# A change to a kernel

A Trainium2 kernel in raw Bass. Each change is traced through the code before it is run; then its result is given, and at the end why.

## The inputs

From the reference program:

~~~python
kernel_name = 'mk_flamingo_gated_d2_seqx_r4_39e561'
~~~

The reference program's inputs, by name, type and shape:

~~~text
x: float32 [16, 112, 512]
ctx_2048: float32 [16, 375, 512]
g_xattn: float32 [2]
g_ffn: float32 [2]
L0_ffn_SU_ug: float32 [512]
L0_ffn_SU_dp: float32 [2048]
L0_ffn_Wscale_ug: float32 [4096]
L0_ffn_Wscale_dp: float32 [512]
L0_ffn_W_up: float32 [2048, 512]
L0_ffn_W_gate: float32 [2048, 512]
L0_ffn_W_down: float32 [512, 2048]
L1_xattn_Wq: float32 [512, 2048]
L1_xattn_Wk: float32 [512, 512]
L1_xattn_Wv: float32 [512, 512]
L1_xattn_Wo: float32 [2048, 512]
L1_xattn_q_norm_w: float32 [128]
L1_xattn_k_norm_w: float32 [128]
L1_ffn_Wa: float32 [512, 1536]
L1_ffn_Wp: float32 [512, 512]
L1_ffn_w_std: float32 [16]
L1_ffn_w_rec: float32 [16]
~~~

## The kernel

This version passes the check below. Parts that the changes do not touch are left out, as marked.

~~~python
from contextlib import ExitStack
import concourse.bass as bass
from concourse import mybir
F32 = mybir.dt.float32
F32R = mybir.dt.float32r
U8 = mybir.dt.uint8
ALU = mybir.AluOpType
ACT = mybir.ActivationFunctionType
AX = mybir.AxisListType
B, S, T, D = 16, 112, 375, 512
P = 128
DC = D // P
# ... lines 13 to 19 left out
INTER = 2048
# ... lines 21 to 44 left out
    def sem(self, name):
        self.semaphores.append(self.nc.alloc_semaphore(f"{self.phase}_{name}"))
        return self.semaphores[-1]
# ... lines 48 to 77 left out
def first_layer(nc, keep, io, bq):
    raw = bq["raw"]
    lead, tmp = CTX * KC * D, CTX * KC * D + STAGE_V + DC * TE
    with Memory(nc, "ab") as m:
# ... lines 82 to 93 left out
        for name in ("x_stored", "k_stored", "xr_stored", "xres_loaded"):
# ... lines 95 to 97 left out
def phase_a(nc, keep, io, ab):
    PAIRS = H // 2
    FINAL = PAIRS - 1
    STAGES = IC.bit_length() - 1
# ... lines 102 to 104 left out
    x_stored, k_stored, v_stored, xr_stored, xres_loaded = (ab[name] for name in ("x_stored", "k_stored", "v_stored", "xr_stored", "xres_loaded"))
    ctx = ab["lead"][0:KP, :, :].rearrange("p n (c d) -> p n c d", c=KC)
    with Memory(nc, "a") as m:
# ... lines 108 to 150 left out
        w_loaded = [[m.sem(f"w_loaded{n}_{h}") for h in range(2)] for n in range(2)]
        ctx_first = [m.sem(f"ctx_first{n}") for n in range(2)]
        w_hi, w_split, cleared = sems("w_hi", "w_split", "cleared")
        x_loaded = m.sem("x_loaded")
# ... lines 155 to 165 left out
        rsum_done, rgate_done, tmp_done, x_done = sems("rsum_done", "rgate_done", "tmp_done", "x_done")
# ... lines 167 to 198 left out
        def _(sp):
# ... lines 200 to 210 left out
            def load_x(b):
                if b:
                    sp.wait_ge(xn_done, b)
                sp.dma_start(xin[:, :], io["x"][b, :, :]).then_inc(x_loaded, 16)
            def load_residual(b):
                if b:
                    sp.wait_ge(x_stored, 16 * b)
                    sp.wait_ge(z_done, b)
                sp.dma_start(xres[:, :], io["x"][b, :, :]).then_inc(xres_loaded, 16)
            def load_weights(n):
                src = io["Wv" if n else "Wk"].rearrange("(c p) n -> p c n", p=P)
                for h in range(2):
                    chunks = slice(2 * h, 2 * h + 2)
                    sp.dma_start(w_raw[:, n, chunks, :], src[:, chunks, :]).then_inc(w_loaded[n][h], 16)
            def store_x(b):
                sp.wait_ge(x_done, b + 1)
                sp.dma_start(io["x1"][b, :, :], xres[:, :]).then_inc(x_stored, 16)
# ... lines 228 to 239 left out
            def store_job(b, n):
                number, kind, u = job(b, n)
                if kind == "ug":
                    sp.wait_ge(job_copied, number + 1)
                    sp.dma_start(io["wug"][u // 2, :, u % 2, :], ug_turned[:, u % 2, :]).then_inc(ug_stored[u % 2], 16)
                    if u + 2 < 2 * IC:
# ... lines 246 to 259 left out
            sp.wait_ge(x_loaded, 16)
# ... lines 261 to 276 left out
            def load_lead(c):
                sp.wait_ge(out_ready, G * (B - CTX + c) + G)
                for n in range(2):
                    sp.wait_ge(ug_stored[n], 16 * IC)
# ... lines 281 to 318 left out
        def _(pool):
# ... lines 320 to 337 left out
            def normalize(b):
                pool.wait_ge(x_scaled, b + 1)
                pool.wait_ge(q_turned, b)
                pool.tensor_scalar(xn[:, :], xin[:, :], x_mv[:, 0:1], x_rstd[:, :], ALU.subtract, ALU.mult).then_inc(xn_done, 1)
# ... lines 342 to 347 left out
            def residual(b):
                pool.wait_ge(xres_loaded, 16 * b + 16)
                pool.wait_ge(tmp_done, b + 1)
                pool.tensor_tensor(xres[:, :], tmp[:, :], xres[:, :], ALU.add).then_inc(x_done, 1)
# ... lines 352 to 356 left out
            def rotate_output(b):
# ... lines 358 to 360 left out
                pool.tensor_tensor(z[:, 0, :], z[:, 0, :], signs[:, :], ALU.mult).then_inc(z_summed, 1)
# ... lines 362 to 399 left out
        def _(act):
            def weights_hi(n):
                for h in range(2):
                    chunks = slice(2 * h, 2 * h + 2)
                    act.wait_ge(w_loaded[n][h], 16)
# ... lines 405 to 532 left out
        def _(dve):
# ... lines 534 to 540 left out
            def moments(b):
                dve.wait_ge(x_loaded, 16 * b + 16)
# ... lines 543 to 550 left out
            def query_lo(b):
                dve.wait_ge(q_hi, b + 1)
                dve.scalar_tensor_tensor(out=qT[1][:, b % 2, :, :], in0=outp[:, 0:DC * S].rearrange("p (g s) -> p g s", g=G),
                                         scalar=float(HD) ** -0.5, in1=f32(qT[0][:, b % 2, :, :]), op0=ALU.mult, op1=ALU.subtract).then_inc(q_split, 1)
# ... lines 555 to 569 left out
            def scale_keys(b, c):
                dve.wait_ge(rk_done, KC * b + c + 1)
                dve.wait_ge(kt_turned, KC * b + c + 1)
                dve.tensor_tensor(kn[:, :].rearrange("p (g d) -> p g d", g=G), keys[0:KP, :].rearrange("p (g d) -> p g d", g=G),
                                  rk[:, :].unsqueeze(2).broadcast_to([KP, G, P]), ALU.mult).then_inc(kn_done, 1)
            def reciprocals(b):
# ... lines 576 to 579 left out
                dve.tensor_scalar(rgate[:, :], rsum[:, :], keep["gates"][0:S, 0:1], None, ALU.mult).then_inc(rgate_done, 1)
            def gated(b):
                dve.wait_ge(back_turned, b + 1)
                dve.wait_ge(rgate_done, b + 1)
                if b:
                    dve.wait_ge(x_done, b)
                dve.tensor_tensor(tmp[:, :].rearrange("p (h d) -> p h d", h=H), outp[0:S, :].rearrange("p (h d) -> p h d", h=H),
                                  rgate[:, :].unsqueeze(2).broadcast_to([S, H, HD]), ALU.mult).then_inc(tmp_done, 1)
            def output_moments(b):
                dve.wait_ge(x_done, b + 1)
# ... lines 590 to 592 left out
            def normalize_output(b):
# ... lines 594 to 596 left out
                dve.tensor_scalar(z[:, 0, :], xres[:, :], keep["mv"][:, b, 0:1], keep["rstd"][:, b, :], ALU.subtract, ALU.mult).then_inc(z_done, 1)
            def rotated_lo(b):
                dve.wait_ge(xr_hi, b + 1)
                dve.scalar_tensor_tensor(out=xr[1][:, :, :], in0=values[:, 0:DC * S].rearrange("p (c s) -> p c s", c=DC),
                                         scalar=float(D) ** -0.5, in1=f32(xr[0][:, :, :]), op0=ALU.mult, op1=ALU.subtract).then_inc(xr_split, 1)
# ... lines 602 to 611 left out
            def key_weights():
                dve.wait_ge(qw_loaded, 32)
                dve.scalar_tensor_tensor(out=keep["qk_w"][:, :], in0=qw[:, 0:1], scalar=float(XHD) ** -0.5, in1=qw[:, 1:2],
                                         op0=ALU.mult, op1=ALU.mult).then_inc(qk_set, 1)
# ... lines 616 to 621 left out
            dve.tensor_scalar(xn[:, :], xin[:, :], x_mv[:, 0:1], x_rstd[:, :], ALU.subtract, ALU.mult).then_inc(xn_done, 1)
# ... lines 623 to 904 left out
IC = INTER // P
# ... lines 906 to 908 left out
def phase_b(nc, keep, io, ab, bq):
    TILES = (4, 4, 2, 4)
    LEAD = 2
    LATE = 4
    ORDER = {7: 0, 9: 1, 11: 2, 13: 3}
    NORMAL = 3 * IC + 4
    SPLIT = {3 * IC + 7: 0, 3 * IC + 8: 1, 3 * IC + 9: 2, 3 * IC + 10: 3}
# ... lines 916 to 920 left out
    GROUPS = len(TILES)
    WIDE = 4 * P
    STEPS = IC * GROUPS
    first_tile = [sum(TILES[:g]) for g in range(GROUPS + 1)]
    x1, x2 = (io[name].rearrange("b s d -> (b s) d").rearrange("(t p) d -> p t d", p=P) for name in ("x1", "x2"))
    xres, tmp, signs, z, zT, xr = (ab[name] for name in ("xres", "tmp", "signs", "z", "zT", "xr"))
    with Memory(nc, "b") as m:
        wug = m.sb("wug", [P, IC - CTX, 2, DC, P])
        wdn = m.sb("wdn", [P, IC - CTX, D])
        xT = [m.sb(f"xT_{n}", [P, DC, WIDE], F32R) for n in ("hi", "lo")]
        wu = [m.sb(f"wu_{n}", [P, 2, 2, DC, P], F32R) for n in ("hi", "lo")]
        wd = [m.sb(f"wd_{n}", [P, 2, D], F32R) for n in ("hi", "lo")]
        silu = m.sb("silu", [P, 2, WIDE])
        hidden = m.sb("hidden", [P, 2, WIDE])
        hT = [m.sb(f"hT_{n}", [P, 2, WIDE], F32R) for n in ("hi", "lo")]
        xio = m.sb("xio", [P, 4, D])
        down_scale = m.sb("down_scale", [P, D])
        down_signs = m.sb("down_signs", [P, IC])
        ug_scale = m.sb("ug_scale", [P, 2 * IC])
        swap = m.sb("swap", [P, H, R], U8)
        wa_raw = ab["stage"][:, 0:WIDTH]
        wa = ab["stage"][:, WIDTH:WIDTH + 2 * D]
        low = ab["stage"][:, WIDTH + 2 * D:WIDTH + 2 * D + 2 * H * R].rearrange("p (n h r) -> p n h r", n=2, h=H)
        head_raw, head_clip, head_scale, half = (
            ab["stage"][:, n:n + 2 * H].rearrange("p (n h) -> p n h", n=2) for n in range(WIDTH + 2 * D + 2 * H * R, WIDTH + 2 * D + 2 * H * R + 8 * H, 2 * H))
        next_x, next_n = bq["xin"][:, 0, :], bq["xn"][:, :]
        next_bn, next_mv, next_ve, next_rstd = (zT[:, a:b] for a, b in ((0, 6), (8, 10), (10, 11), (11, 12)))
        next_w = bq["raw"][:, :].rearrange("p (c n) -> p c n", c=DC)
        up = [m.ps(f"up{n}", [P, 512]) for n in range(2)]
        gate = [m.ps(f"gate{n}", [P, 512]) for n in range(2)]
# ... lines 951 to 957 stand in the diff
        scales_loaded, signed, scale_done = (m.sem(n) for n in ("scales_loaded", "signed", "scale_done"))
        wu_hi, wu_split, wd_hi, wd_split = m.sem("wu_hi"), m.sem("wu_split"), m.sem("wd_hi"), m.sem("wd_split")
        gu_ready, silu_done, h_done, h_hi, h_split = (m.sem(n) for n in ("gu_ready", "silu_done", "h_done", "h_hi", "h_split"))
        x1_done, x1_counted, x1_moments, x1_shifted, x1_scaled = (m.sem(n) for n in ("x1_done", "x1_counted", "x1_moments", "x1_shifted", "x1_scaled"))
        z_done, z_summed, z_turned, z_copied, z_rotated, xr_hi, xr_split = (
            m.sem(n) for n in ("z_done", "z_summed", "z_turned", "z_copied", "z_rotated", "xr_hi", "xr_split"))
        head_loaded, halved, clipped, head_scaled, swapped = (m.sem(n) for n in ("head_loaded", "halved", "clipped", "head_scaled", "swapped"))
        wa_loaded, wa_stored, low_done, wa_scaled, wa_placed, wa_done = (
            m.sem(n) for n in ("wa_loaded", "wa_stored", "low_done", "wa_scaled", "wa_placed", "wa_done"))
        block = m.block()
        def ug_chunk(c):
            if c < CTX:
                return ab["lead"][:, (B + c) % CTX, 0:2 * D].rearrange("p (n d k) -> p n d k", n=2, d=DC)
            return wug[:, c - CTX, :, :, :]
        def down_chunk(c):
            return ab["lead"][:, (B + c) % CTX, 2 * D:3 * D] if c < CTX else wdn[:, c - CTX, :]
        def turned(n, g):
            return xT[n][:, :, :] if g % 2 else ab["first"][:, n, :, :]
        def place(t):
            g, c = divmod(t, IC)
            return g, c, t % 2, TILES[g] * P
        @block.sync
        def _(sp):
            def load_weights(c):
                sp.dma_start(ug_chunk(c), io["wug"][c, :, :, :].rearrange("p n (d k) -> p n d k", d=DC)).then_inc(w_loaded[c], 16)
                sp.dma_start(down_chunk(c), io["wdn"][c, :, :]).then_inc(w_loaded[c], 16)
            def load_turned(g):
                if g >= 2:
                    sp.wait_ge(gu_ready, IC * (g - 1))
                sp.wait_ge(ab["xr_stored"], 32 * B if g == GROUPS - 1 else 32 * final)
                cols = slice(P * first_tile[g], P * first_tile[g + 1])
                for n in range(2):
                    sp.dma_start(f32(turned(n, g)[:, :, 0:TILES[g] * P]), io["xt"][n, :, :, cols]).then_inc(xt_loaded[g], 16)
            def load_x(g):
                if g:
                    sp.wait_ge(x_stored, 16 * first_tile[g])
                sp.wait_ge(ab["x_stored"], 16 * B if g == GROUPS - 1 else 16 * final)
                sp.dma_start(xio[:, 0:TILES[g], :], x1[:, first_tile[g]:first_tile[g + 1], :]).then_inc(x_loaded, 16)
# ... lines 996 to 998 left out
            def store(g):
                for k in range(TILES[g]):
                    t = first_tile[g] + k
                    sp.wait_ge(x_done, t + 1)
                    sp.dma_start(x2[:, t, :], xio[:, k, :]).then_inc(x_stored, 16)
# ... lines 1004 to 1006 left out
            sp.dma_start(down_scale[:, :], io["Wscale_dp"].rearrange("(a n) -> a n", a=1).broadcast_to([P, D])).then_inc(scales_loaded, 16)
            for c in range(LEAD, 4):
                load_weights(c)
            sp.wait_ge(x1_done, 1)
            sp.dma_start(io["x1"][final, :, :], xres[:, :]).then_inc(ab["x_stored"], 16)
            for c in range(4, IC):
# ... lines 1013 to 1027 left out
                    store_ordered(c - 1)
                sp.dma_start(wa_raw, io["Wa"].rearrange("(c p) n -> c p n", p=P)[c, :, :]).then_inc(wa_loaded, 16)
            sp.wait_ge(wa_done, 2 * DC)
            store_ordered(DC - 1)
            def load_next():
                sp.wait_ge(z_turned, 1)
                sp.wait_ge(x_stored, 16)
                sp.dma_start(next_x, x2[:, 0, :]).then_inc(next_loaded, 16)
                sp.wait_ge(wa_stored, 16 * DC)
                sp.wait_ge(wu_split, 3 * IC + CTX)
                sp.wait_ge(wd_split, 3 * IC + CTX)
                for n in range(G):
                    cols = slice(n * D, (n + 1) * D)
                    sp.dma_start(next_w[:, :, cols], io["Wq"].rearrange("(c p) n -> p c n", p=P)[:, :, cols]).then_inc(bq["wq_loaded"][n], 16)
            for g in range(GROUPS):
                if g + 2 < GROUPS:
                    load_turned(g + 2)
                if g + 1 == GROUPS:
                    load_next()
                store(g)
                if g + 1 < GROUPS:
# ... lines 1049 to 1060 stand in the diff
                source, target = (z[:, n, :].rearrange("p (a two n) -> p a two n", two=2, n=P << stage) for n in (stage, 1 - stage))
# ... lines 1062 to 1072 stand in the diff
            pool.tensor_tensor(next_rstd, next_ve, keep["neghalf"][:, 0:1], ALU.pow).then_inc(next_scaled, 1)
        @block.scalar
        def _(act):
            def weights_hi(t):
                g, c, p, width = place(t)
                if g == 0 and c >= LEAD:
                    act.wait_ge(w_loaded[c], 32)
                act.activation(wu[0][:, p, :, :, :], ug_chunk(c), ACT.Copy).then_inc(wu_hi, 1)
            for t in range(2):
                weights_hi(t)
            act.wait_ge(scales_loaded, 48)
            for t in range(STEPS):
                g, c, p, width = place(t)
                if t == LATE + 1:
                    act.wait_ge(z_turned, 1)
# ... lines 1088 to 1093 stand in the diff
                if t + 2 < STEPS:
                    weights_hi(t + 2)
                if t in SPLIT:
                    act.wait_ge(bq["wq_loaded"][0], 16)
                    act.wait_ge(gu_ready, 3 * IC)
                    act.activation(ab["first"][:, 0, SPLIT[t], :], next_w[:, SPLIT[t], 0:D], ACT.Copy).then_inc(next_hi, 1)
                if t == LATE + 1:
                    act.wait_ge(z_rotated, 1)
                    act.wait_ge(ab["xr_stored"], 32 * final)
                    act.activation(xr[0][:, :, :], up[LATE % 2][:, 0:DC * S].rearrange("p (c s) -> p c s", c=DC), ACT.Copy,
                                   scale=float(D) ** -0.5).then_inc(xr_hi, 1)
        @block.vector
        def _(dve):
            def weights_lo(t):
                g, c, p, width = place(t)
                dve.wait_ge(wu_hi, t + 1)
                dve.tensor_tensor(wu[1][:, p, :, :, :], ug_chunk(c), f32(wu[0][:, p, :, :, :]), ALU.subtract).then_inc(wu_split, 1)
            def clip_scales():
                dve.wait_ge(head_loaded, 32)
                dve.tensor_scalar(head_clip, head_raw, CLIP, None, ALU.max).then_inc(clipped, 1)
                dve.tensor_scalar(swap[:, :, :], head_raw[:, 1, :].unsqueeze(2).broadcast_to([P, H, R]), THRESHOLD, None, ALU.is_gt).then_inc(swapped, 1)
            def columns(n, width):
                return wa[:, n * D:(n + 1) * D].rearrange("p (h d) -> p h d", h=H)[:, :, width]
            def order_weights(c):
                dve.wait_ge(head_scaled, 1)
                dve.wait_ge(wa_loaded, 16 * c + 16)
                for n, first in enumerate((QL, KL)):
                    dve.tensor_tensor(low[:, n, :, :], wa_raw[:, first:first + H * R].rearrange("p (h r) -> p h r", h=H),
                                      head_scale[:, 1, :].unsqueeze(2).broadcast_to([P, H, R]), ALU.mult).then_inc(low_done, 1)
                if c:
                    dve.wait_ge(wa_stored, 16 * c)
                for n, first in enumerate((QS, KS)):
                    dve.tensor_tensor(columns(n, slice(0, DS)), wa_raw[:, first:first + H * DS].rearrange("p (h d) -> p h d", h=H),
                                      head_scale[:, 0, :].unsqueeze(2).broadcast_to([P, H, DS]), ALU.mult).then_inc(wa_scaled, 1)
# ... lines 1128 to 1138 left out
            dve.tensor_tensor(ug_scale[:, 0:IC], ug_scale[:, 0:IC], down_signs[:, :], ALU.mult).then_inc(signed, 1)
            dve.tensor_scalar(down_scale[:, :], down_scale[:, :], float(INTER) ** -0.5, keep["gates"][:, 2:3],
                              ALU.mult, ALU.mult).then_inc(scale_done, 1)
            dve.wait_ge(signed, 1)
            for t in range(STEPS):
                g, c, p, width = place(t)
                dve.wait_ge(silu_done, t + 1)
                dve.scalar_tensor_tensor(out=hidden[:, p, 0:width], in0=up[p][:, 0:width], scalar=ug_scale[:, c:c + 1],
                                         in1=silu[:, p, 0:width], op0=ALU.mult, op1=ALU.mult).then_inc(h_done, 1)
                dve.wait_ge(wd_hi, t + 1)
                dve.tensor_tensor(wd[1][:, p, :], down_chunk(c), f32(wd[0][:, p, :]), ALU.subtract).then_inc(wd_split, 1)
# ... lines 1150 to 1158 left out
                if t == 1:
                    dve.wait_ge(x1_scaled, 1)
                    dve.tensor_scalar(z[:, 0, :], xres[:, :], keep["mv"][:, final, 0:1], keep["rstd"][:, final, :],
                                      ALU.subtract, ALU.mult).then_inc(z_done, 1)
                if t == LATE + 1:
                    dve.wait_ge(xr_hi, 1)
                    dve.scalar_tensor_tensor(out=xr[1][:, :, :], in0=up[LATE % 2][:, 0:DC * S].rearrange("p (c s) -> p c s", c=DC),
                                             scalar=float(D) ** -0.5, in1=f32(xr[0][:, :, :]), op0=ALU.mult, op1=ALU.subtract).then_inc(xr_split, 1)
                if t == LATE + 2:
                    clip_scales()
                if t in ORDER:
                    order_weights(ORDER[t])
                if t == NORMAL:
                    dve.wait_ge(next_loaded, 16)
                    dve.bn_stats(next_bn, next_x).then_inc(next_counted, 1)
                    dve.wait_ge(next_counted, 1)
                    dve.bn_aggr(next_mv, next_bn).then_inc(next_moments, 1)
                if t == NORMAL + 1:
                    dve.wait_ge(next_scaled, 1)
                    dve.wait_ge(ab["x_stored"], 16 * B)
                    dve.tensor_scalar(next_n, next_x, next_mv[:, 0:1], next_rstd, ALU.subtract, ALU.mult)
                if t in SPLIT:
                    dve.wait_ge(next_hi, SPLIT[t] + 1)
# ... lines 1182 to 1193 stand in the diff
            def project(t):
                g, c, p, width = place(t)
                pe.wait_ge(wu_split, t + 1)
                if c == 0 and g:
                    pe.wait_ge(xt_loaded[g], 32)
                if t >= 2:
                    pe.wait_ge(h_done, t - 1)
                for n, out in ((1, gate[p]), (0, up[p])):
                    if t == LATE + 2 and n == 0:
                        pe.wait_ge(xr_split, 1)
                    for k, (s, r) in enumerate(PASSES):
                        for d in range(DC):
                            last = pe.matmul(out[:, 0:width], wu[s][:, p, n, d, :], turned(r, g)[:, d, 0:width],
                                             start=k == 0 and d == 0, stop=k == len(PASSES) - 1 and d == DC - 1)
                last.then_inc(gu_ready, 1)
            def reduce(t):
                g, c, p, width = place(t)
                pe.wait_ge(h_split, t + 1)
                pe.wait_ge(wd_split, t + 1)
                if c == 0 and g:
                    pe.wait_ge(x_done, first_tile[g])
                for b in range(TILES[g]):
                    for k, (s, r) in enumerate(PASSES):
                        last = pe.matmul(y[b][:, :], hT[s][:, p, b * P:(b + 1) * P], wd[r][:, p, :],
                                         start=c == 0 and k == 0, stop=c == IC - 1 and k == len(PASSES) - 1)
                    if c == IC - 1:
                        last.then_inc(y_ready, 1)
# ... lines 1221 to 1238 left out
def phase_c_queries(nc, keep, io, wo, bq, qd):
    TILES = B * S // P
# ... lines 1241 to 1244 left out
    with Memory(nc, "q") as m:
# ... lines 1246 to 1253 left out
        squares = qd["squares"]
# ... lines 1255 to 1257 left out
        qn = qd["qn"]
# ... lines 1259 to 1261 left out
        w_loaded = bq["wq_loaded"]
        w_hi, w_split, wo_hi, wo_split = (m.sem(n) for n in ("w_hi", "w_split", "wo_hi", "wo_split"))
        wo_loaded, wo_rest_loaded = [m.sem(f"wo_loaded{n}") for n in range(2)], m.sem("wo_rest_loaded")
        x_loaded = [m.sem(f"x_loaded{n}") for n in range(2)]
        q_stored = qd["q_stored"]
# ... lines 1267 to 1275 left out
        def _(sp):
            def load_x(b, p, half):
                sp.dma_start(xin[:, p, :], io["x2"].rearrange("b s d -> (b s) d").rearrange("(t p) d -> t p d", p=P)[b, :, :]).then_inc(x_loaded[p], 16)
            def head(cur):
                sp.wait_ge(bq["x2_stored"], 16 * TILES)
            def body(before, cur, after):
# ... lines 1282 to 1292 left out
                if cur and not after:
                    sp.wait_ge(q_stored[0], 16 + 16)
                    for t in range(RAW):
                        sp.dma_start(qd["q_raw"][:, t, :, :], io["q1"][:, HPG * t:HPG * t + HPG, 0:S]).then_inc(qd["q_loaded"][t], 16)
                        sp.dma_start(qd["k_raw"][:, t, :], io["k1"][0, :, t, :]).then_inc(qd["k_loaded"][t], 16)
                        sp.dma_start(qd["v_raw"][:, t, :, :], io["v1"][0, :, :, t * P:(t + 1) * P]).then_inc(qd["v_loaded"][t], 16)
                    sp.dma_start(wo_raw[:, TILES:H, :], wo_heads[:, TILES:H, :]).then_inc(wo_rest_loaded, 16)
# ... lines 1300 to 1303 left out
            batches(sp, head, body, TILES)
        @block.gpsimd
        def _(pool):
# ... lines 1307 to 1320 left out
            batches(pool, lambda cur: None, body, TILES)
        @block.scalar
        def _(act):
            act.sem_inc(q_copied, 2)
            act.sem_inc(w_hi, 1)
            def weights_hi(n):
                act.wait_ge(w_loaded[n], 16)
# ... lines 1328 to 1338 left out
            def body(before, cur, after):
                for n in range(G):
# ... lines 1341 to 1346 left out
                    if n == (SPLIT_WO if cur else 0) and before:
# ... lines 1348 to 1350 left out
                        if not cur:
                            act.wait_ge(wo_rest_loaded, 16)
                            act.activation(wo[0][:, TILES:H, :], wo_raw[:, TILES:H, :], ACT.Copy).then_inc(wo_hi, 1)
# ... lines 1354 to 1358 left out
            batches(act, head, body, TILES)
        @block.vector
        def _(dve):
# ... lines 1362 to 1365 left out
            dve.sem_inc(x_loaded[0], 16)
            for n in range(2):
                dve.sem_inc(q_stored[n], 16)
            def moments(b, p, half):
                dve.wait_ge(x_loaded[p], 16 * half + 16)
                dve.bn_stats(x_bn[:, p, :], xin[:, p, :]).then_inc(x_counted, 1)
                tile = b + 1
                if not isinstance(tile, int):
                    tile = dve.to_reg(tile)
                    dve.wait_ge(w_loaded[0], 16)
                dve.wait_ge(x_counted, tile)
                dve.bn_aggr(x_mv[:, p, :], x_bn[:, p, :]).then_inc(x_moments, 1)
            def normalize(b, p, half):
                dve.wait_ge(x_scaled, b + 1)
                dve.tensor_scalar(xn[:, :], xin[:, p, :], x_mv[:, p, 0:1], x_rstd[:, p:p + 1],
                                  ALU.subtract, ALU.mult).then_inc(xn_done, 1)
# ... lines 1382 to 1394 left out
            def scale(b, n):
# ... lines 1396 to 1398 left out
                dve.tensor_tensor(qn[:, n % 2, :].rearrange("p (h d) -> p h d", h=G), q_bank[n][:, :].rearrange("p (h d) -> p h d", h=G),
                                  rq[:, n % 2, :].unsqueeze(2).broadcast_to([P, G, XHD]), ALU.mult).then_inc(qn_done, 1)
            def body(before, cur, after):
                for n in range(G):
# ... lines 1403 to 1412 left out
                    if n == (SPLIT_WO if cur else 0) and before:
# ... lines 1414 to 1416 left out
                        if not cur:
                            dve.wait_ge(wo_hi, TILES + 1)
                            dve.tensor_tensor(wo[1][:, TILES:H, :], wo_raw[:, TILES:H, :], f32(wo[0][:, TILES:H, :]), ALU.subtract).then_inc(wo_split, 1)
                    if n == TURN_X and after:
                        x_lo(*after)
            batches(dve, head, body, TILES)
        @block.tensor
        def _(pe):
# ... lines 1425 to 1460 left out
            batches(pe, head, body, TILES)
def phase_c_attention(nc, keep, io, wo, qd):
    HEADS = B * H
    GROUPS = B * G
# ... lines 1465 to 1468 left out
    TILES = B * S // P
    SPREAD = (5, 4, 5, 4, 5, 4, 5) + (G,) * (TILES // 2)
# ... lines 1471 to 1482 left out
    def finished(u):
        i, heads = tile_at((u - LAG) // 2)
        return i if u % 2 == 0 and i is not None and heads[-1] == H - 1 else None
    with Memory(nc, "c") as m:
        q_raw, k_raw, v_raw = qd["q_raw"], qd["k_raw"], qd["v_raw"]
        q, k = ([m.sb(f"{name}_{n}", shape, F32R) for n in ("hi", "lo")] for name, shape in (("q", [P, RING, HPG, P]), ("k", [P, RING, KC * P])))
        q, k = [part[:, :, :, 0:S] for part in q], [part[:, :, 0:TE] for part in k]
        v = [m.sb(f"v_{n}", [KP, RING, KC, P], F32R) for n in ("hi", "lo")]
        pT = [m.sb(f"pT_{n}", [KP, 2, KC, HPG, S], F32R) for n in ("hi", "lo")]
        xin = m.sb("xin", [P, 2, D])
        xout = m.sb("xout", [P, 2, D])
        xnorm = m.sb("xnorm", [P, 2, D])
        x_bn, x_mv = m.sb("x_bn", [P, 2, 6]), m.sb("x_mv", [P, 2, 2])
        x_ve, x_rstd = m.sb("x_ve", [P, 2]), m.sb("x_rstd", [P, 2])
        probs = qd["probs"]
        nmax, sums, rsum = (m.sb(n, [S, 2 * H]) for n in ("nmax", "sums", "rsum"))
        m.sb("room", [P, 56])
        oT = [m.sb(f"oT_{n}", [P, H, TOKENS], F32R) for n in ("hi", "lo")]
        score = [m.ps(f"score{n}", [P, 512]) for n in range(AHEAD)]
        turned = [m.ps(f"turned{n}", [P, 512]) for n in range(2)]
# ... lines 1503 to 1509 stand in the diff
        out_ready, o_hi, o_split, projected, x_done = (m.sem(n) for n in ("out_ready", "o_hi", "o_split", "projected", "x_done"))
        x_counted, x_moments, x_shifted, x_scaled, n_done = (m.sem(n) for n in ("x_counted", "x_moments", "x_shifted", "x_scaled", "n_done"))
        block = m.block()
        def by_tiles(tensor):
            return tensor.rearrange("b s d -> (b s) d").rearrange("(t p) d -> t p d", p=P)
        @block.sync
        def _(sp):
            def load(t):
                b, g = divmod(t, G)
                r = t % RAW
                if t >= RAW:
                    sp.wait_ge(q_split, t - RAW + 1)
                sp.dma_start(q_raw[:, r, :, :], io["q1"][:, HPG * g:HPG * g + HPG, b * S:(b + 1) * S]).then_inc(q_loaded[r], 16)
                if t >= RAW:
                    sp.wait_ge(k_split, t - RAW + 1)
                sp.dma_start(k_raw[:, r, :], io["k1"][b, :, g, :]).then_inc(k_loaded[r], 16)
                if t >= RAW:
                    sp.wait_ge(v_split, t - RAW + 1)
                sp.dma_start(v_raw[:, r, :, :], io["v1"][b, :, :, g * P:(g + 1) * P]).then_inc(v_loaded[r], 16)
            def load_x(i):
                if i >= 2:
                    sp.wait_ge(x_done, i - 1)
                sp.dma_start(xin[:, i % 2, :], by_tiles(io["x2"])[i, :, :]).then_inc(x_loaded[i % 2], 16)
            def store(i):
                sp.wait_ge(x_done, i + 1)
                sp.dma_start(by_tiles(io["x3"])[i, :, :], xout[:, i % 2, :]).then_inc(x_stored[i % 2], 16)
                sp.wait_ge(n_done, i + 1)
                sp.dma_start(by_tiles(io["xn3"])[i, :, :], xnorm[:, i % 2, :]).then_inc(n_stored[i % 2], 16)
            for i in range(2):
                sp.wait_ge(qd["q_stored"][i], 16 * (B * S // P // 2) + 16)
            for i in range(2):
                load_x(i)
            def load_next():
                sp.wait_ge(q_split, GROUPS)
                sp.wait_ge(k_split, GROUPS)
                sp.wait_ge(v_split, GROUPS)
                for n, name in enumerate(WEIGHTS[0:3]):
                    sp.dma_start(qd["w_raw"][:, n, :, :], io["wa"][int(name[1]) + (G if name[0] == "k" else 0), :, :, :]).then_inc(qd["w_loaded"][name], 16)
                sp.wait_ge(turned_ready, HEADS)
                for i in range(2):
                    sp.wait_ge(n_stored[i], 32)
                for j in range(BPG):
                    sp.dma_start(qd["xn"][j], io["xn3"][j, :, :]).then_inc(qd["xn_loaded"][j], 16)
            for t in range(RAW, GROUPS + 9):
                if t < GROUPS:
                    load(t)
                if t == GROUPS + 1:
                    load_next()
                i = finished(2 * (t - RAW - 4)) if t >= RAW + 6 else None
                if i is not None:
# ... lines 1560 to 1568 stand in the diff
                pool.wait_ge(rsum_done, n + 1)
                pool.tensor_tensor(probs[:, n % AHEAD, :], probs[:, n % AHEAD, :], rsum[:, n % (2 * H):n % (2 * H) + 1].broadcast_to([S, T]),
                                   ALU.mult).then_inc(scaled, 1)
            def values_lo(t):
                pool.wait_ge(v_hi, t + 1)
                pool.tensor_tensor(v[1][:, t % RING, :, :], v_raw[:, t % RAW, :, :], f32(v[0][:, t % RING, :, :]), ALU.subtract).then_inc(v_split, 1)
            def deviations(i):
                pool.wait_ge(x_moments, i + 1)
                pool.tensor_tensor(x_ve[:, i % 2:i % 2 + 1], x_mv[:, i % 2, 1:2], keep["ln_eps"][:, :], ALU.add).then_inc(x_shifted, 1)
                pool.wait_ge(x_shifted, i + 1)
                pool.tensor_tensor(x_rstd[:, i % 2:i % 2 + 1], x_ve[:, i % 2:i % 2 + 1], keep["neghalf"][:, 0:1], ALU.pow).then_inc(x_scaled, 1)
            def queries_lo(t):
                pool.wait_ge(q_hi, t + 1)
                pool.tensor_tensor(q[1][:, t % RING, :, :], q_raw[:, t % RAW, :, :], f32(q[0][:, t % RING, :, :]), ALU.subtract).then_inc(q_split, 1)
            def keys_lo(t):
                pool.wait_ge(k_hi, t + 1)
                pool.tensor_tensor(k[1][:, t % RING, :], k_raw[:, t % RAW, :], f32(k[0][:, t % RING, :]), ALU.subtract).then_inc(k_split, 1)
            for t in range(2):
                queries_lo(t)
            for n in range(2):
# ... lines 1589 to 1605 left out
        def _(act):
            def queries_hi(t):
                act.wait_ge(q_loaded[t % RAW], 16 * (t // RAW) + 16)
# ... lines 1609 to 1611 left out
            def keys_hi(t):
                act.wait_ge(k_loaded[t % RAW], 16 * (t // RAW) + 16)
# ... lines 1614 to 1616 left out
            def values_hi(t):
                act.wait_ge(v_loaded[t % RAW], 16 * (t // RAW) + 16)
# ... lines 1619 to 1635 left out
            def out_hi(t):
                b, g = divmod(t, G)
                if t == 0:
                    for n in range(2):
                        act.wait_ge(qd["q_stored"][n], 16 * (B * S // P // 2) + 16)
# ... lines 1641 to 1673 left out
        def _(dve):
# ... lines 1675 to 1698 left out
            def finish(i):
                dve.wait_ge(projected, H * i + H)
                dve.wait_ge(x_loaded[i % 2], 16 * (i // 2) + 16)
                if i >= 2:
                    dve.wait_ge(x_stored[i % 2], 16 * (i // 2))
                dve.scalar_tensor_tensor(out=xout[:, i % 2, :], in0=y[:, :], scalar=keep["gates"][:, 1:2], in1=xin[:, i % 2, :],
                                         op0=ALU.mult, op1=ALU.add).then_inc(x_done, 1)
            def moments(i):
                dve.wait_ge(x_done, i + 1)
# ... lines 1708 to 1710 left out
            def normalize(i):
                dve.wait_ge(x_scaled, i + 1)
                if i >= 2:
                    dve.wait_ge(n_stored[i % 2], 16 * (i // 2))
                dve.tensor_scalar(xnorm[:, i % 2, :], xout[:, i % 2, :], x_mv[:, i % 2, 0:1], x_rstd[:, i % 2:i % 2 + 1],
                                  ALU.subtract, ALU.mult).then_inc(n_done, 1)
# ... lines 1717 to 1742 left out
        def _(pe):
# ... lines 1744 to 1772 left out
            def project(s):
                i, heads = tile_at(s)
                for h in heads:
# ... lines 1776 to 1778 left out
                    if h == 0 and i:
                        pe.wait_ge(x_done, i)
# ... lines 1781 to 1797 left out
def phase_d(nc, keep, io, qd):
# ... lines 1799 to 1837 left out
    with Memory(nc, "f") as m:
        last_raw = m.sb("last_raw", [P, DC, P])
        raw = [qd["w_raw"][:, n, :, :] for n in range(3)] + [last_raw[:, :, :]]
# ... lines 1841 to 1843 left out
        xn = qd["xn"]
# ... lines 1845 to 1857 left out
        w_loaded = qd["w_loaded"]
        w_hi, w_split, wp_hi, wp_split = (m.sem(n) for n in ("w_hi", "w_split", "wp_hi", "wp_split"))
        xn_loaded = qd["xn_loaded"]
        xin_loaded = [m.sem(f"xin_loaded{p}") for p in range(2)]
        x_stored = [m.sem(f"x_stored{p}") for p in range(2)]
# ... lines 1863 to 1865 left out
        out_ready, o_hi, o_split, y_ready, x_done = (m.sem(n) for n in ("out_ready", "o_hi", "o_split", "y_ready", "x_done"))
# ... lines 1867 to 1878 left out
        def _(sp):
# ... lines 1880 to 1883 left out
            def load_weight(name):
                if name == "v":
                    sp.dma_start(wide_raw[:, :, :], io["Wa"].rearrange("(c p) n -> p c n", p=P)[:, :, V0:V0 + D]).then_inc(w_loaded[name], 16)
                elif name == "p":
                    sp.wait_ge(w_split, weights.index("v") + 1)
                    sp.dma_start(wide_raw[:, :, :], io["Wp"].rearrange("(c p) n -> p c n", p=P)).then_inc(w_loaded[name], 16)
                else:
                    if int(name[1]) >= 2:
                        sp.wait_ge(w_split, weights.index(name[0] + str(int(name[1]) - 2)) + 1)
                    sp.dma_start(raw_of(name), io["wa"][int(name[1]) + (G if name[0] == "k" else 0), :, :, :]).then_inc(w_loaded[name], 16)
            def load_residual(b):
                if b >= 2:
                    sp.wait_ge(x_done, b - 1)
                sp.dma_start(xin[:, b % 2, :], io["x3"][b, :, :]).then_inc(xin_loaded[b % 2], 16)
            def store(b):
                sp.wait_ge(x_done, b + 1)
                sp.dma_start(io["out"][b, :, :], xout[:, b % 2, :]).then_inc(x_stored[b % 2], 16)
            for name in weights[3:-1]:
                load_weight(name)
            for b in range(BPG, 2 * BPG):
                load_normal(b)
            load_weight("p")
            for b in range(2):
                load_residual(b)
            for b in range(2 * BPG, 3 * BPG):
                load_normal(b)
            for b in range(B):
                store(b)
# ... lines 1912 to 1917 stand in the diff
                sp.wait_ge(x_stored[p], 16 * (B // 2))
        @block.gpsimd
        def _(pool):
            for t in range(QUADS):
                r = t % RING
                pool.wait_ge(rsum_done, t + 1)
                pool.tensor_tensor(probs[:, r, :, :], probs[:, r, :, :], rsum[:, r, :].unsqueeze(2).broadcast_to([S, HPG, S]),
                                   ALU.mult).then_inc(scaled, 1)
        @block.scalar
# ... lines 1927 to 1932 stand in the diff
                act.wait_ge(w_loaded[name], 16)
                if name == "v":
                    act.activation(w[0][:, :, 2 * D:], wide_raw[:, :, :], ACT.Copy).then_inc(w_hi, 1)
                else:
                    act.activation(w[0][:, :, weight_of(name)], raw_of(name), ACT.Copy).then_inc(w_hi, 1)
            def item_hi(g, name):
                src, n = bank(g, name), int(name[1])
                act.wait_ge(work_ready, number(g, name))
                if name[0] == "x":
                    act.activation(xT[0][:, g % 2, n, :], src[:, 0:GS], ACT.Copy).then_inc(work_hi, 1)
                elif name[0] == "q":
                    act.activation(q[0][:, g % 2, n, :], src[:, 0:GS], ACT.Copy, scale=scale).then_inc(work_hi, 1)
                elif name[0] == "k":
                    act.activation(k[0][:, g % 2, n, :], src[:, 0:GS], ACT.Copy).then_inc(work_hi, 1)
                else:
                    act.activation(v[:, (BPG * g + n) % V_RING, :], src[0:S, :], ACT.Copy).then_inc(work_hi, 1)
            def exps(t):
                act.wait_ge(max_done, t + 1)
                if t >= RING:
                    act.wait_ge(turned_ready, t - RING + 1)
                for j in range(HPG):
# ... lines 1954 to 1957 left out
            def out_hi(b):
                act.wait_ge(out_ready, b + 1)
                if b:
                    act.wait_ge(y_ready, b)
# ... lines 1962 to 1996 left out
        def _(dve):
# ... lines 1998 to 2009 left out
            def item_lo(g, name):
# ... lines 2011 to 2016 left out
                elif name[0] == "q":
                    dve.scalar_tensor_tensor(out=q[1][:, g % 2, n, :], in0=src[:, 0:GS], scalar=scale, in1=f32(q[0][:, g % 2, n, :]),
                                             op0=ALU.mult, op1=ALU.subtract).then_inc(work_lo, 1)
# ... lines 2020 to 2040 left out
            def finish(b):
                p = b % 2
                dve.wait_ge(y_ready, b + 1)
                dve.wait_ge(xin_loaded[p], 16 * (b // 2) + 16)
                if b >= 2:
                    dve.wait_ge(x_stored[p], 16 * (b // 2))
                dve.scalar_tensor_tensor(out=xout[:, p, :], in0=bank(b, "y")[0:S, :], scalar=keep["gates"][0:S, 3:4], in1=xin[:, p, :],
                                         op0=ALU.mult, op1=ALU.add).then_inc(x_done, 1)
# ... lines 2049 to 2095 left out
        def _(pe):
            ident = keep["ident"]
            def free_bank(g, name):
# ... lines 2099 to 2104 left out
                if uses[used][1] == "y":
                    pe.wait_ge(x_done, uses[used][0] + 1)
# ... lines 2107 to 2172 left out
            def project(b):
# ... lines 2174 to 2181 left out
                last.then_inc(y_ready, 1)
# ... lines 2183 to 2212 left out
def flamingo_layers(nc, ins, out):
# ... lines 2214 to 2219 left out
    io["wug"] = nc.dram_tensor("wug", [IC, P, 2, D], F32).ap()
    io["wdn"] = nc.dram_tensor("wdn", [IC, P, D], F32).ap()
# ... lines 2222 to 2224 left out
    with Memory(nc, "keep") as m:
# ... lines 2226 to 2230 left out
            "first": mq.sb("first", [P, 2, DC, D], F32R),
            "xin": mq.sb("xin", [P, 2, D]),
            "xn": mq.sb("xn", [P, D]),
            "wq_loaded": [m.sem(f"wq_loaded{n}") for n in range(G)],
            "x2_stored": m.sem("x2_stored"),
        }
        first_layer(nc, keep, io, bq)
        with Memory(nc, "qd", side="right") as shared:
            shared.sb("room", [P, 56])
            raws, rows = (shared.sb(name, [P, n]) for name, n in (("raws", RAW * (HPG * S + TE + KC * P)), ("rows", 3 * D)))
            qd = {
                "q_raw": raws[:, 0:RAW * HPG * S].rearrange("p (r j s) -> p r j s", r=RAW, j=HPG),
                "k_raw": raws[:, RAW * HPG * S:RAW * (HPG * S + TE)].rearrange("p (r n) -> p r n", r=RAW),
                "v_raw": raws[0:KP, RAW * (HPG * S + TE):RAW * (HPG * S + TE + KC * P)].rearrange("p (r c n) -> p r c n", r=RAW, c=KC),
                "w_raw": raws[:, 0:3 * D].rearrange("p (n c k) -> p n c k", n=3, c=DC),
                "squares": rows[:, 0:D],
                "qn": rows[:, D:3 * D].rearrange("p (n d) -> p n d", n=2),
                "probs": rows[0:S, 0:4 * T].rearrange("p (n t) -> p n t", n=4),
                "xn": [rows[0:S, j * D:(j + 1) * D] for j in range(3)] + [raws[0:S, 3 * D:4 * D]],
                "q_stored": [m.sem(f"q1_stored{i}") for i in range(2)],
# ... lines 2251 to 2257 stand in the diff
                phase_c_queries(nc, keep, io, wo, bq, qd)
                bq_scope.close()
                phase_c_attention(nc, keep, io, wo, qd)
            phase_d(nc, keep, io, qd)
_INS = {"x": "x", "ctx": "ctx_2048", "g_xattn": "g_xattn", "g_ffn": "g_ffn"}
for _layer, _names in (("L0_ffn", ("SU_ug", "SU_dp", "Wscale_ug", "Wscale_dp", "W_up", "W_gate", "W_down")),
                       ("L1_xattn", ("Wq", "Wk", "Wv", "Wo", "q_norm_w", "k_norm_w")),
                       ("L1_ffn", ("Wa", "Wp", "w_std", "w_rec"))):
    for _name in _names:
        _INS[_name] = f"{_layer}_{_name}"
def kernel(**inputs):
    import numpy as _np
    import concourse.bacc as _bacc
    from concourse import mybir as _mybir
    from concourse.bass_utils import run_bass_kernel_spmd as _run
    nc = _bacc.Bacc("TRN2", target_bir_lowering=False, num_devices=1)
    arrays, ins = {}, {}
    for short, name in _INS.items():
        a = _np.ascontiguousarray(inputs[name])
        arrays[f"in_{name}_dram"] = a
# ... lines 2278 to 2282 left out
~~~

## The check

Each version is built for the chip and then run in the instruction-level simulator with its race detector on. The run must end, and the outputs must be finite and agree with the reference within bounds. A version can fail by a data race, a semaphore race, a deadlock, NaN or inf, wrong values, a read of memory that it has not written, or a refusal by the build. The simulator fills memory that was never written with NaN and refuses most reads of bytes that still belong to an earlier tile.

## Change 1, to the kernel above

~~~diff
--- before.py
+++ after.py
@@ -951,7 +951,7 @@
         y = [m.ps(f"y{n}", [P, 512]) for n in range(4)]
         w_loaded = [m.sem(f"w_loaded{c}") for c in range(IC)]
         xt_loaded = [m.sem(f"xt_loaded{g}") for g in range(GROUPS)]
-        x_loaded, x_done, y_ready, y_scaled = (m.sem(n) for n in ("x_loaded", "x_done", "y_ready", "y_scaled"))
+        x_loaded, x_done, y_ready, down_scaled = (m.sem(n) for n in ("x_loaded", "x_done", "y_ready", "down_scaled"))
         x_stored = bq["x2_stored"]
         next_loaded, next_counted, next_moments, next_shifted, next_scaled, next_hi = (
             m.sem(n) for n in ("next_loaded", "next_counted", "next_moments", "next_shifted", "next_scaled", "next_hi"))
@@ -1049,12 +1049,20 @@
                     load_x(g + 1)
         @block.gpsimd
         def _(pool):
+            def scale_down(c):
+                if c >= LEAD:
+                    pool.wait_ge(w_loaded[c], 32)
+                pool.tensor_tensor(down_chunk(c), down_chunk(c), down_scale[:, :], ALU.mult).then_inc(down_scaled, 1)
+            pool.wait_ge(scale_done, 1)
+            for c in range(LEAD):
+                scale_down(c)
             pool.wait_ge(ab["xres_loaded"], 16 * B)
             pool.tensor_tensor(xres[:, :], tmp[:, :], xres[:, :], ALU.add).then_inc(x1_done, 1)
             pool.wait_ge(x1_moments, 1)
             pool.tensor_tensor(keep["ve"][:, final:B], keep["mv"][:, final, 1:2], keep["ln_eps"][0:S, :], ALU.add).then_inc(x1_shifted, 1)
             pool.wait_ge(x1_shifted, 1)
             pool.tensor_tensor(keep["rstd"][:, final, :], keep["ve"][:, final:B], keep["neghalf"][0:S, 0:1], ALU.pow).then_inc(x1_scaled, 1)
+            scale_down(2)
             pool.wait_ge(z_done, 1)
             pool.tensor_tensor(z[:, 0, :], z[:, 0, :], signs[:, :], ALU.mult).then_inc(z_summed, 1)
             for stage in range(2):
@@ -1062,11 +1070,15 @@
                 pool.wait_ge(z_summed, 2 * stage + 1)
                 pool.tensor_tensor(target[:, :, 0, :], source[:, :, 0, :], source[:, :, 1, :], ALU.add).then_inc(z_summed, 1)
                 pool.tensor_tensor(target[:, :, 1, :], source[:, :, 0, :], source[:, :, 1, :], ALU.subtract).then_inc(z_summed, 1)
+            for c in range(3, 10):
+                scale_down(c)
             pool.wait_ge(head_loaded, 32)
             pool.memset(half, 0.5).then_inc(halved, 1)
             pool.wait_ge(halved, 1)
             pool.wait_ge(clipped, 1)
             pool.tensor_tensor(head_scale, head_clip, half, ALU.pow).then_inc(head_scaled, 1)
+            for c in range(10, IC):
+                scale_down(c)
             pool.wait_ge(next_moments, 1)
             pool.tensor_tensor(next_ve, next_mv[:, 1:2], keep["ln_eps"][:, :], ALU.add).then_inc(next_shifted, 1)
             pool.wait_ge(next_shifted, 1)
@@ -1088,6 +1100,8 @@
                     act.activation(zT[:, :], gate[LATE % 2][:, 0:DC * S], ACT.Copy).then_inc(z_copied, 1)
                 act.wait_ge(gu_ready, t + 1)
                 act.activation(silu[:, p, 0:width], gate[p][:, 0:width], ACT.Silu, scale=ug_scale[:, IC + c:IC + c + 1]).then_inc(silu_done, 1)
+                if g == 0:
+                    act.wait_ge(down_scaled, c + 1)
                 act.activation(wd[0][:, p, :], down_chunk(c), ACT.Copy).then_inc(wd_hi, 1)
                 act.wait_ge(h_done, t + 1)
                 act.activation(hT[0][:, p, 0:width], hidden[:, p, 0:width], ACT.Copy).then_inc(h_hi, 1)
@@ -1182,12 +1196,8 @@
                     dve.tensor_tensor(ab["first"][:, 1, SPLIT[t], :], next_w[:, SPLIT[t], 0:D], f32(ab["first"][:, 0, SPLIT[t], :]), ALU.subtract)
                 if c == IC - 1:
                     dve.wait_ge(x_loaded, 16 * g + 16)
-                    dve.wait_ge(scale_done, 1)
                     for k in range(TILES[g]):
                         dve.wait_ge(y_ready, first_tile[g] + k + 1)
-                        dve.tensor_tensor(y[k][:, :], y[k][:, :], down_scale[:, :], ALU.mult).then_inc(y_scaled, 1)
-                    for k in range(TILES[g]):
-                        dve.wait_ge(y_scaled, first_tile[g] + k + 1)
                         dve.tensor_tensor(xio[:, k, :], y[k][:, :], xio[:, k, :], ALU.add).then_inc(x_done, 1)
         @block.tensor
         def _(pe):
@@ -1503,7 +1513,8 @@
         outp = m.ps("outp", [P, 512])
         y = m.ps("y", [P, 512])
         q_loaded, k_loaded, v_loaded = qd["q_loaded"], qd["k_loaded"], qd["v_loaded"]
-        x_loaded, x_stored, n_stored = ([m.sem(f"{n}{i}") for i in range(2)] for n in ("x_loaded", "x_stored", "n_stored"))
+        x_loaded = [m.sem(f"x_loaded{i}") for i in range(2)]
+        x_stored, n_stored = qd["x3_stored"], qd["n3_stored"]
         q_hi, q_split, k_hi, k_split, v_hi, v_split = (m.sem(n) for n in ("q_hi", "q_split", "k_hi", "k_split", "v_hi", "v_split"))
         scores_ready, max_done, probs_ready, rsum_done, scaled = (m.sem(n) for n in ("scores_ready", "max_done", "probs_ready", "rsum_done", "scaled"))
         turned_ready, pT_hi, pT_split = m.sem("turned_ready"), m.sem("pT_hi"), m.sem("pT_split")
@@ -1560,9 +1571,6 @@
                     store(i)
                     if i + 2 < TILES:
                         load_x(i + 2)
-            for i in range(2):
-                sp.wait_ge(x_stored[i], 16 * (TILES // 2))
-                sp.wait_ge(n_stored[i], 16 * (TILES // 2))
         @block.gpsimd
         def _(pool):
             def scale(n):
@@ -1912,6 +1920,9 @@
                 if b + 2 < B:
                     load_residual(b + 2)
                 if b % BPG == BPG - 1 and b // BPG + 3 < NG:
+                    for i in range(2):
+                        sp.wait_ge(qd["x3_stored"][i], 16 * (B * S // P // 2))
+                        sp.wait_ge(qd["n3_stored"][i], 16 * (B * S // P // 2))
                     for n in range(BPG):
                         load_normal((b // BPG + 3) * BPG + n)
             for p in range(2):
@@ -1927,6 +1938,9 @@
         def _(act):
             def output_weights_hi(n):
                 act.wait_ge(w_loaded["p"], 16)
+                for i in range(2):
+                    act.wait_ge(qd["x3_stored"][i], 16 * (B * S // P // 2))
+                    act.wait_ge(qd["n3_stored"][i], 16 * (B * S // P // 2))
                 part = slice(n * DC // WP_PARTS, (n + 1) * DC // WP_PARTS)
                 act.activation(wp[0][:, part, :], wide_raw[:, part, :], ACT.Copy).then_inc(wp_hi, 1)
             def weights_hi(name):
@@ -2251,7 +2265,7 @@
                 "w_loaded": {name: m.sem(f"w_loaded_{name}") for name in WEIGHTS},
                 "xn_loaded": [m.sem(f"xn_loaded{j}") for j in range(BPG)],
             }
-            for name in ("q_loaded", "k_loaded", "v_loaded"):
+            for name in ("q_loaded", "k_loaded", "v_loaded", "x3_stored", "n3_stored"):
                 qd[name] = [m.sem(f"{name}{i}") for i in range(RAW)]
             with Memory(nc, "o", side="right") as outer:
                 wo = [outer.sb(f"wo_{n}", [P, H, D], F32R) for n in ("hi", "lo")]
~~~

### Trace

1. The hunks in order.
 - Phase b semaphores: `y_scaled` goes and `down_scaled` comes.
 - gpsimd: `scale_down(c)` multiplies `down_chunk(c)` in place by `down_scale`. It is called for c 0..1, then 2, then 3..9, then 10..15.
 - scalar: `act.wait_ge(down_scaled, c + 1)` when g == 0.
 - vector: the in-PSUM scaling of `y[k]` goes, with its waits on `scale_done` and `y_scaled`.
 - Phase c: `x_stored`, `n_stored` become `qd["x3_stored"]`, `qd["n3_stored"]`, and the closing sync waits go.
 - Phase d: waits on these are added on sync (inside the `b % BPG` branch) and on scalar (`output_weights_hi`).
 - `qd`: two new lists of RAW semaphores each.

2. Algebra. y = sum over c of hT_c.T @ wd_c, with output columns D on the free axis. `down_scale` is [P, D], the same row on every partition, with `gates[:, 2:3]` (a per-partition scalar) folded in. Multiplying `down_chunk(c)` [P, D] columnwise before the hi/lo split gives the same product if gates holds one value on all partitions. Before, gates scaled token rows; now it scales the weight's input rows. A use such as `keep["gates"][0:S, 0:1]` for one layer gate points to a broadcast scalar. Values agree.

3. Who reads `down_chunk(c)`? ACT's `wd[0]` copy and DVE's `wd[1]` = `down_chunk(c)` − `wd[0]`. For g == 0 ACT waits `down_scaled` ≥ c+1. Pool increments in order c = 0..15, so c+1 means chunks 0..c are done, each core's share included, because a semaphore gates completion. DVE waits `wd_hi` ≥ t+1, which follows that ACT copy. For g ≥ 1, ACT has already passed c+1 = 16. Both readers see scaled bytes.

4. Is the load visible to Pool? `scale_down` waits `w_loaded[c]` ≥ 32 for c ≥ LEAD = 2. For c < 2 there is no Pool wait, and `weights_hi` on ACT has the same `c >= LEAD` test. Chunks 0 and 1 come from `ab["lead"]` if CTX ≥ 2, or from an earlier load (`load_lead(c)` in phase a). Whether phase a's end awaits that load is on lines left out. The old ACT and DVE read `down_chunk(0)` without a wait in this phase, so completion must be ordered at or before phase b's start for every engine, or through another wait on ACT. Phase a's blocks close between; the printed lines show no ACT-only wait for them. `weights_hi(0)` is ACT's first printed action and has none. Pool's start stands in the same place.

5. Does the loop get stuck? `scale_down(0)` waits `scale_done` ≥ 1. DVE issues this before its loop, after waits on lines left out, presumably `scales_loaded`; sync issues the `down_scale` load before its `x1_done` wait. The sync part before `load_weights(LEAD..3)` needs nothing from Pool. The DVE lines 1128 to 1138 may contain preparation such as `weights_lo` for t 0..1 and x1 moments. Could DVE wait for `x1_done` before `scale_done`? `x1_done` now stands behind `scale_done` on Pool. Visible code puts `if t == 1: wait x1_scaled` within the loop, and lines 1150 to 1158 directly precede it in the loop body, where the x1 moments could stand. The pre-loop region is eleven lines and need not hold them; this is a residual doubt.

6. First trips with Pool: chunks 0 and 1, then `x1_done`. Pool's `x1_moments` depends on DVE after `x1_done`. If the moments are at t = 0, DVE must pass `silu_done` 1, `wd_hi` 1 (needs `down_scaled` 1, given). `scale_down(2)` waits `w_loaded[2]`, issued by sync in the loop over LEAD..3 before its `x1_done` wait: free. Then Pool waits `z_done`, from DVE at t = 1; DVE needs `wd_hi` 2, hence `down_scaled` 2, given before. Then ACT at t = 2 needs `down_scaled` 3: given before `z_done`. At t = 3 ACT needs 4, which follows the z stages on Pool. Those stages need only `z_done`. No cycle.

7. Then chunks 3..9 wait `w_loaded[3..9]`. Chunk 3 is loaded early; 4 and up follow sync's `x1_done`, already satisfied, though lines 1013 onward may add waits such as `store_ordered` in later blocks. For c in 4..15 the old ACT also waited for the same loads at `weights_hi(c)`, two steps earlier than the `wd` copy, so a load order that worked still serves. PE's rotation of z at t = LATE + 1 = 5 depends on `z_summed`, emitted before chunks 3..9.

8. The next Pool wait is `head_loaded`, then `clipped`, from DVE `clip_scales` at t = LATE+2 = 6. Reaching t = 6 needs `wd_hi` 7, so `down_scaled` 7: within 3..9. Chunks 7, 8, 9 (t 7..9): `order_weights` at t = 7 waits `head_scaled`, which Pool gives after chunk 9 and `clipped`. Chunk 9's load must not depend on DVE past t = 7. Sync loads 4..IC; are the `wa`/`head` loads and `store_ordered` inside that loop? Line 1013's region is hidden, but the printed `store_ordered(c - 1)` is followed by a `wa_raw` load indexed by c over DC, a separate loop whose body follows. Chunk loads use free SBUF `wdn` (c ≥ CTX), so no release wait is needed. `head_loaded` could precede or follow; the old DVE waited on it at t = 6, before which ACT had run `weights_hi` for chunks up to 8. Does sync's `wa_stored` loop precede the chunk loads? `order_weights(3)` is at t = 13, when chunk 15 is already required; the passing code forced loads independent of this. Chunks 10..15 then run after `head_scaled`, which needs only t = 6. ACT at t = 10 needs 11: available. Closed.

9. End of Pool: `next_moments` at t = NORMAL = 52, far later. Fine. Operand legality: Pool on SBUF fp32, three [P, D] operands; legal.

10. WAR on `ab["lead"]`/`wdn` chunks: ACT `weights_hi` reads `ug_chunk`, columns 0:2D of lead, while Pool writes 2D:3D. Disjoint. `load_next` reuses `bq["raw"]` after `wd_split` ≥ 3·IC+CTX; Pool's writes finished before `wd_hi`.

11. DVE epilogue: `tensor_tensor(xio, y[k], xio)` has one PSUM input and waits `y_ready` and `x_loaded`. PE's next group waits `x_done` ≥ first_tile[g], after the PSUM read. `y_ready` for tile k fires while PE writes other banks y[b]; each y is its own 2 KiB bank. Since PE no longer waits for a second loop, nothing else is lost. `scale_done` on DVE protected only the removed read.

12. Phase c/d: the semaphores now live in scope m ("keep"), created RAW each; indices 0 and 1 need RAW ≥ 2. `load_next` already waits `n_stored[i]` ≥ 32, and the XN reads j < 3 need tiles 0..2 : n_stored[0] ≥ 32 covers tiles 0 and 2, n_stored[1] ≥ 32 covers 1 and 3. Thresholds 16·(14/2) = 112 each, TILES = 1792/128 = 14.

13. The removed waits let phase c end with x3/xn3 stores in flight. Who reads or overwrites? In phase d, sync issues `load_normal(3..5)` and then `load_residual(0), (1)`, `load_normal(6..8)` before any new wait. `load_normal(3..5)` reads `io["xn3"][b]`: if BPG = 3, rows 112·3..112·6−1 = 336..671, tiles 2..5. `load_normal(8)` covers rows up to 1007, tile 7. x3 stores of tiles ≤ 7 are long before the end, but order needs a wait: phase c's `dve` waits `n_stored[i%2]` ≥ 16·(i//2) at normalize(i), i = 13: n_stored[1] ≥ 96 and i = 12: n_stored[0] ≥ 96, so tiles 0..11 are stored before the last normalize, and sync waits `n_done` 14 to issue the last store. Likewise x_stored ≥ 96. So sync knows tiles 0..11 landed: rows 0..1535, batches 0..12. Residuals 0, 1 and normals to 8 are safe.

14. Inside the store loop: b = 2 satisfies b % 3 == 2 and 0 + 3 < NG, with NG = 16/3 rounded up = 6, so waits come before `load_normal(9..)`. `load_residual(b + 2)` stands ahead of that branch in its own trip and follows it in order in the later trips, up to b = 13 (batch 15). Rows of batch 4 are safe. Closed.

15. SBUF reuse: `xout` and `xnorm` in phase c are left-side scope "c", freed and reused in phase d while tiles 12 and 13 may still be stored from them. Phase d tensors overlaying `xout`/`xnorm` could be written early. ACT's added wait in `output_weights_hi` guards `wp[0]`, suggesting the author placed `wp` over those bytes. Other overlays (`w`, `xT`) have positions on left-out lines 1799 to 1857. Writers of `wp[1]` follow `wp_hi`, so they are covered too.

16. The riskiest points are the hidden overlay of step 15 and the hidden preamble of step 5; both carry matching deliberate waits, and no printed line breaks. The forecast is a pass, closed for the riskiest new access, Pool's in-place scaling, by `act.wait_ge(down_scaled, c + 1)`.

Verdict before the run: it passes the check (chance of passing: 73 in 100).

### Result

The version passed the check. It also gave the right result on a Trainium2 chip.

## Why change 1 passed

A near version deadlocked:

~~~text
DeadlockException: Deadlock detected!
simulate(): machine quiescent with 38 timeline(s) still parked — deadlock:
  core 0 I-10013: parked on SemWait { wait: SyncWait { sync_type: semaphore, id: 176, ant_name: Some("b_wa_done"), wait_mode: sem_ge_imm, wait_value: Some(2), wait_reg: None }, receive_overhead_ns: 0 }
  core 0 I-10109: parked on SemWait { wait: SyncWait { sync_type: semaphore, id: 168, ant_name: Some("b_clipped"), wait_mode: sem_ge_imm, wait_value: Some(1), wait_reg: None }, receive_overhead_ns: 35 }
[cut]
~~~

From that version to this one:

~~~diff
--- before.py
+++ after.py
@@ -1071,5 +1071,5 @@
                 pool.tensor_tensor(target[:, :, 0, :], source[:, :, 0, :], source[:, :, 1, :], ALU.add).then_inc(z_summed, 1)
                 pool.tensor_tensor(target[:, :, 1, :], source[:, :, 0, :], source[:, :, 1, :], ALU.subtract).then_inc(z_summed, 1)
-            for c in range(3, 6):
+            for c in range(3, 10):
                 scale_down(c)
             pool.wait_ge(head_loaded, 32)
@@ -1078,5 +1078,5 @@
             pool.wait_ge(clipped, 1)
             pool.tensor_tensor(head_scale, head_clip, half, ALU.pow).then_inc(head_scaled, 1)
-            for c in range(6, IC):
+            for c in range(10, IC):
                 scale_down(c)
             pool.wait_ge(next_moments, 1)
~~~

The deciding place is Pool's queue around `pool.wait_ge(clipped, 1)`. The rule comes from the code: each engine's stream here blocks at its waits, so a wait must not stand before an increment that its own satisfaction needs.

DVE calls `clip_scales()` at t = LATE + 2 = 6, after `dve.wait_ge(wd_hi, t + 1)`, that is 7. ACT gives the seventh `wd_hi` only after `act.wait_ge(down_scaled, c + 1)`, also 7. So Pool must scale chunks 0 to 6 before it waits for `clipped`. `for c in range(3, 10)`, after chunks 0, 1 and 2, brings `down_scaled` to 10.

The near version had `range(3, 6)`: `down_scaled` stopped at 6. ACT waited for 7, DVE for `wd_hi` 7, and Pool for `clipped`, with `scale_down(6)` behind that wait. The message names `b_clipped` at 1, which is Pool's wait. `b_wa_done` at 2 is likely sync's wait, a consequence: `order_weights` starts at t = 7. The ACT and DVE waits are in the part cut off.

By the printed lines `range(3, 7)` would reach 7 as well; not run.

The trace in hindsight. Step 8 decided it: "Reaching t = 6 needs `wd_hi` 7, so `down_scaled` 7: within 3..9".

Two counts in step 8, "up to 8" and "chunk 15 is already required", rest on left-out lines. The printed waits before `clip_scales()` and `order_weights(3)` imply only chunks up to 7 and 14. Both counts hold if DVE calls `weights_lo(t + 2)` in lines 1150 to 1158, since that call waits for `weights_hi(t + 2)`.

Steps 12 to 14 guessed BPG = 3 (in step 12 as "j < 3"). Its value is not printed; the four `xn` entries suggest 4, and the waits would then come at b = 3, with the reads before them still inside tiles 0..11.

Steps 4, 5, 7 and 15 rested on left-out lines. The pass settles the load order and the preamble of step 5, and shows no fault in the overlay of step 15.

To carry over. When work is moved onto an in-order engine queue that also waits for another engine, count how many of its increments the other engines need before they can satisfy that wait, and check that all of them stand ahead of it.
